# Sharing the one-hot slot matrices between Vector and Scalar, with re-timed statistics, norms, stores and powers

A Trainium2 kernel in raw Bass, reviewed for correctness before it was run.

## The reference

~~~python
import numpy as np
import jax
import jax.numpy as jnp
def _softmax(x, axis=-1):
    return jax.nn.softmax(x, axis=axis)
def _gelu(x):
    return jax.nn.gelu(x, approximate=True)
def _silu(x):
    return jax.nn.silu(x)
def _sigmoid(x):
    return jax.nn.sigmoid(x)
def _layernorm(x, axis=-1, eps=1e-05):
    m = jnp.mean(x, axis=axis, keepdims=True)
    v = jnp.var(x, axis=axis, keepdims=True)
    return (x - m) / jnp.sqrt(v + eps)
def _scatter_add(tgt, idx, src, axis=0):
    return tgt.at[idx].add(src)
def _segment_sum(src, seg, n):
    return jax.ops.segment_sum(src, seg, n)
kernel_name = 'mk_macaron_d1_jaxref_r8_aeec90'
def setup_inputs(seed: int=0):
    np.random.seed(seed)
    _w = jnp.asarray
    def _L0_attn_setup():
        import jax, jax.numpy as jnp
        import numpy as np
        B, L, D, P = (4, 512, 128, 32)
        EPS = 1e-08
        def _feature_map(x):
            return jax.nn.elu(x) + 1.0
        key = jax.random.key(seed)
        kx, kq, kk, kv, kp = jax.random.split(key, 5)
        x = jax.random.normal(kx, (B, L, D), dtype=jnp.float32)
        scale = 1.0 / np.sqrt(D)
        Wq = jax.random.uniform(kq, (D, D), jnp.float32, -scale, scale)
        Wk = jax.random.uniform(kk, (D, D), jnp.float32, -scale, scale)
        Wv = jax.random.uniform(kv, (D, D), jnp.float32, -scale, scale)
        g = jax.random.normal(kp, (D, P), dtype=jnp.float32)
        proj, _ = jnp.linalg.qr(g, mode='reduced')
        return {'x': x, 'Wq': Wq, 'Wk': Wk, 'Wv': Wv, 'proj': proj}
    _L0_attn_in = _L0_attn_setup()
    def _L0_ffn_setup():
        import jax, jax.numpy as jnp
        import numpy as np
        D_MODEL = 128
        D_FF = 512
        N_EXPERTS = 4
        key = jax.random.key(seed)
        ks = jax.random.split(key, 8)
        s_in = 1.0 / np.sqrt(D_MODEL)
        s_ff = 1.0 / np.sqrt(D_FF)
        x = jax.random.normal(ks[0], (4, 256, D_MODEL), dtype=jnp.float32)
        W1 = jax.random.uniform(ks[1], (N_EXPERTS, D_MODEL, D_FF), jnp.float32, -s_in, s_in)
        b1 = jax.random.uniform(ks[2], (N_EXPERTS, D_FF), jnp.float32, -s_in, s_in)
        W2 = jax.random.uniform(ks[3], (N_EXPERTS, D_FF, D_MODEL), jnp.float32, -s_ff, s_ff)
        b2 = jax.random.uniform(ks[4], (N_EXPERTS, D_MODEL), jnp.float32, -s_ff, s_ff)
        Wg = jax.random.uniform(ks[5], (D_MODEL, N_EXPERTS), jnp.float32, -s_in, s_in)
        bg = jax.random.uniform(ks[6], (N_EXPERTS,), jnp.float32, -s_in, s_in)
        return {'x': x, 'W1': W1, 'b1': b1, 'W2': W2, 'b2': b2, 'Wg': Wg, 'bg': bg}
    _L0_ffn_in = _L0_ffn_setup()
    _d = {'L0_attn_x': _L0_attn_in['x'], 'L0_attn_Wq': _L0_attn_in['Wq'], 'L0_attn_Wk': _L0_attn_in['Wk'], 'L0_attn_Wv': _L0_attn_in['Wv'], 'L0_attn_proj': _L0_attn_in['proj'], 'L0_ffn_W1': _L0_ffn_in['W1'], 'L0_ffn_b1': _L0_ffn_in['b1'], 'L0_ffn_W2': _L0_ffn_in['W2'], 'L0_ffn_b2': _L0_ffn_in['b2'], 'L0_ffn_Wg': _L0_ffn_in['Wg'], 'L0_ffn_bg': _L0_ffn_in['bg']}
    _x0 = _d['L0_attn_x']
    _d['L0_attn_x'] = jax.random.normal(jax.random.fold_in(jax.random.key(seed), 1), (2, 2048, 128), dtype=_x0.dtype)
    del _x0
    return _d
def reference(L0_attn_x, L0_attn_Wq, L0_attn_Wk, L0_attn_Wv, L0_attn_proj, L0_ffn_W1, L0_ffn_b1, L0_ffn_W2, L0_ffn_b2, L0_ffn_Wg, L0_ffn_bg):
    def _L0_attn_ref(x, Wq, Wk, Wv, proj):
        import jax, jax.numpy as jnp
        import numpy as np
        B, L, D, P = (4, 512, 128, 32)
        EPS = 1e-08
        def _feature_map(x):
            return jax.nn.elu(x) + 1.0
        q = jnp.einsum('bld,ed->ble', x, Wq)
        k = jnp.einsum('bld,ed->ble', x, Wk)
        v = jnp.einsum('bld,ed->ble', x, Wv)
        q_prime = _feature_map(q @ proj)
        k_prime = _feature_map(k @ proj)
        kv = jnp.einsum('blp,bld->bpd', k_prime, v)
        num = jnp.einsum('blp,bpd->bld', q_prime, kv)
        z = 1.0 / (jnp.sum(q_prime, axis=-1, keepdims=True) + EPS)
        return num * z
    def _L0_ffn_ref(x, W1, b1, W2, b2, Wg, bg):
        import jax, jax.numpy as jnp
        import numpy as np
        D_MODEL = 128
        D_FF = 512
        N_EXPERTS = 4
        gate_logits = jnp.einsum('bld,de->ble', x, Wg) + bg
        idx = jnp.argmax(jax.nn.softmax(gate_logits, axis=-1), axis=-1)
        h = jnp.einsum('bld,edf->belf', x, W1) + b1[None, :, None, :]
        h = jax.nn.gelu(h, approximate=False)
        y = jnp.einsum('belf,efd->beld', h, W2) + b2[None, :, None, :]
        onehot = jax.nn.one_hot(idx, N_EXPERTS, dtype=x.dtype)
        out = jnp.einsum('beld,ble->bld', y, onehot)
        return out
    x = L0_attn_x
    x = x + 0.5 * _L0_ffn_ref(_layernorm(x, axis=-1), L0_ffn_W1, L0_ffn_b1, L0_ffn_W2, L0_ffn_b2, L0_ffn_Wg, L0_ffn_bg)
    x = x + _L0_attn_ref(_layernorm(x, axis=-1), L0_attn_Wq, L0_attn_Wk, L0_attn_Wv, L0_attn_proj)
    x = x + 0.5 * _L0_ffn_ref(_layernorm(x, axis=-1), L0_ffn_W1, L0_ffn_b1, L0_ffn_W2, L0_ffn_b2, L0_ffn_Wg, L0_ffn_bg)
    return x
_drawn_inputs = setup_inputs
def setup_inputs(seed=0):
    import zlib
    import numpy as np
    out = dict(_drawn_inputs(seed))
    spreads = {}
    factors = {}
    for name, (base, spread) in spreads.items():
        noise = np.random.default_rng([zlib.crc32(name.encode()), seed]).standard_normal(out[name].shape)
        drawn = base * np.exp(spread * noise) if base else spread * noise
        out[name] = jnp.asarray(drawn.astype(out[name].dtype))
    for name, factor in factors.items():
        out[name] = (out[name] * factor).astype(out[name].dtype)
    return out
~~~

## The kernel before

This version passed the check below.

Parts that the change does not touch are left out, as marked.

~~~python
import concourse.bass as bass
from concourse import mybir
from contextlib import ExitStack
import itertools
class Stage:
    def __init__(self, sem):
        self.sem = sem
    def done(self, instruction):
        instruction.then_inc(self.sem, 1)
def need(eng, stage, j):
    if j >= 0:
        eng.wait_ge(stage.sem, j + 1)
class Chain:
    def __init__(self, eng, sem):
        self.eng, self.sem, self.n = eng, sem, 0
    def did(self, instruction, wait=True):
        instruction.then_inc(self.sem, 1)
        self.n += 1
        if wait:
            self.eng.wait_ge(self.sem, self.n)
def build(nc, x, wq, wk, wv, proj, w1, b1, w2, b2, wg, bg, out):
    f32, bf16, i32 = mybir.dt.float32, mybir.dt.bfloat16, mybir.dt.int32
    ALU, ACT, AX = mybir.AluOpType, mybir.ActivationFunctionType, mybir.AxisListType
    P = 128
    B, L, D = x.shape
    NE, _, F = w1.shape
    R = proj.shape[1]
    NC = F // P
    T = L // P
    V = T + NE - 1
    GS = 4
    NG = T // GS
    SW = F + NC + D
    WG = 96
    RW = D + 16
    VW = 20
    EPS_LN, EPS_Z = 1e-5, 1e-8
    BANK = 512
    NSLAB, NXN, NHT = 7, 8, 5
    CHUNK = 4
    XN = (4, 2)
# ... lines 42 to 44 left out
    rows0 = [nc.dram_tensor(f"rows0_{b}", (L, RW), f32, kind="Internal").ap() for b in range(B)]
    rows1 = [nc.dram_tensor(f"rows1_{b}", (L, RW), f32, kind="Internal").ap() for b in range(B)]
    rows0_v = [r.rearrange("(p t) c -> p t c", t=T) for r in rows0]
    rows1_v = [r.rearrange("(p t) c -> p t c", t=T) for r in rows1]
    with ExitStack() as ctx:
        def sb(name, shape, dt=f32):
            return ctx.enter_context(nc.sbuf_tensor(name, shape, dt))
        def several(name, shape, n, dt=f32):
            return [sb(f"{name}{i}", shape, dt) for i in range(n)]
        def sem(name):
            return ctx.enter_context(nc.semaphore(name))
        def stages(prefix, names):
            return {n: Stage(sem(f"s_{prefix}_{n}")) for n in names.split()}
        W1 = sb("W1", [P, NE * SW])
# ... lines 59 to 102 left out
        KQ = several("KQ", [P, 2, T * R], B)
        KM = several("KM", [P, 2, T * R], B)
        KR = sb("KR", [P, T * R])
        GT = sb("GT", [P, P])
        KV = sb("KV", [P, GS, D])
        KVg = sb("KVg", [P, GS, NE])
        LGX = several("LGX", [P, T, NE], B)
        lgn = sb("lgn", [P, NE, T])
        QT = sb("QT", [P, NG * P])
        DEN = sb("DEN", [P, T])
        DENE = sb("DENE", [P, T])
        Z = sb("Z", [P, T])
        lgm, lg, eq, pref, wh, wh3 = (sb(n, [P, NE, T]) for n in ("lgm", "lg", "eq", "pref", "wh", "wh3"))
        top, first, pos = (sb(n, [P, T]) for n in ("top", "first", "pos"))
        hot = sb("hot", [P, NE, T], bf16)
        cum = sb("cum", [P, NE * T])
        pos_i, tile_i, slot_i = (sb(n, [P, T], i32) for n in ("pos_i", "tile_i", "slot_i"))
        A1 = sb("A1", [P, T, T], bf16)
        AV = sb("AV", [P, T, 2, T], bf16)
        SL = sb("SL", [P, T, P], bf16)
        end_i, flo_i = sb("end_i", [P, NE - 1], i32), sb("flo_i", [P, NE - 1], i32)
        vis = sb("vis", [P, NE - 1])
        ge, ge2 = sb("ge", [P, NE - 1, VW]), sb("ge2", [P, NE - 1, VW])
        exf, qv, own = (sb(n, [P, VW]) for n in ("exf", "qv", "own"))
        tab = sb("tab", [P, 2, T])
        tok = sb("tok", [P, T])
        src = [several(f"src{f}_", [P, T], B, i32) for f in range(2)]
        v_slab, v_exp, v_row = ([several(f"{n}{f}_", [P, VW], B, i32) for f in range(2)] for n in ("v_slab", "v_exp", "v_row"))
        mask = [several(f"mask{f}_", [P, VW], B) for f in range(2)]
        U = several_psum(ctx, nc, "U", 3, BANK, f32)
        DN = several_psum(ctx, nc, "DN", 2, BANK, f32)
        TR, = several_psum(ctx, nc, "TR", 1, BANK, f32)
# ... lines 135 to 138 left out
        s_rows1 = [sem(f"s_rows1_{b}") for b in range(B)]
        s_const, s_constd = sem("s_const"), sem("s_constd")
        s_fold, s_foldd, s_warm, s_av = sem("s_fold"), sem("s_foldd"), sem("s_warm"), sem("s_av")
        s_slab = [sem(f"s_slab{k}") for k in range(NSLAB)]
        s_gather = [[sem(f"s_gather{b}_{t}") for t in range(T)] for b in range(B)]
        s_scatter, s_issued = sem("s_scatter"), sem("s_issued")
        s_dve = sem("s_dve")
        ln0 = stages("ln0", "ve rstd")
        fr = stages("fr", "xT xTs mm")
        rt = stages("rt", "lgn lgm a1 hot cnt cb sl inv tab visit src")
        ffn = stages("ffn", "norm xT xTs up hT down res out")
        sd = stages("sd", "xT xTs mm")
        la = stages("la", "ve rstd kq exp kr gt gts kv kvs qT qTs")
        lb = stages("lb", "num x2 ve rstd")
        block = ctx.enter_context(nc.Block(no_gpsimd_drain=True))
        def ph_of(f, b):
            return 2 * f + b
        def g_rows(f, b):
            return (G0, G1)[f][b]
        def row(f, b, t, lo=0, n=D):
            return g_rows(f, b)[:, t * RW + lo:t * RW + lo + n]
        def cols(b, lo, n, c):
            return G0[b][:, :].rearrange("p (t c) -> p t c", c=RW)[:, lo:lo + n, c]
        GROUPS = ((0, 1), (1, 1), (2, 1), (3, 1), (4, 1), (5, 1), (6, 2), (8, 2), (10, 2), (12, 2), (14, 2))
        GROUP_AT = (-4, -3, -2, -1, 0, 1, 2, 4, 6, 8, 10)
        NORM_LATE = (-5, -4, -3, -2, -1, 0, 1, 1, 2, 3, 4, 5, 6, 7, 8, 9)
        NORM_EARLY = (-5, -4, -3, -2, -1, 0, 0, 1, 1, 2, 2, 3, 3, 4, 5, 6)
        def groups_of(ph, v):
            return ([(ph, j) for j, at in enumerate(GROUP_AT) if at == v] +
                    [(ph + 1, j) for j, at in enumerate(GROUP_AT) if at + V == v and ph + 1 < 2 * B])
        def group(ph, j):
            return ph * len(GROUPS) + j
        def group_of_tile(k):
            ph, t = divmod(k, T)
            return group(ph, max(j for j, (first, _) in enumerate(GROUPS) if first <= t))
        def norms_of(ph, v):
            def at(p):
                return NORM_EARLY if p in (1, 2) else NORM_LATE
            return ([(ph, t) for t in range(T) if at(ph)[t] == v and (ph, v) != (0, 0)] +
                    [(ph + 1, t) for t in range(T) if ph + 1 < 2 * B and at(ph + 1)[t] + V == v])
        def tau(ph, t):
            return ph * T + t
        def chunk_ahead(s, lead):
            ph, v = divmod(s + lead, V)
            return (ph, v) if ph < 2 * B and v % CHUNK == 0 else None
        def loaded(eng, table, ph, lo, unit):
            f, b = divmod(ph, 2)
            _, values = nc.values_load_multi_w_load_instructions(
                table[f][b][0:1, lo:lo + CHUNK], engines=[eng.engine], min_val=0, max_val=(NE - 1) * unit,
                skip_runtime_bounds_check_because="DVE keeps experts within 0..NE-1 and tiles within 0..T-1")
            return [e.with_bounds(min_val=max(0, v - T + 1) * unit, max_val=min(NE - 1, v) * unit)
                    for v, e in zip(range(lo, V), values)]
        UP_LEAD, RES_LEAD, SLAB_LEAD = 3, 2, 5
        HOT0, HOT1 = 4, 8
        FIRST0, FIRST1 = HOT0 + 4, HOT1 + 4
        TURNS = (9, 12, 15)
        @block.sync
        def _(eng):
            H = T // 2
            w1_v = W1[:, :].rearrange("p (e k) -> p e k", e=NE)
            w2_v = W2[:, :].rearrange("p (c e d) -> p e c d", e=NE, d=D)
            def load_x(b, i):
                n = T // XN[b]
                eng.dma_start(X0[b][:, i * n:(i + 1) * n, :], x_b[b][:, i * n:(i + 1) * n, :]).then_inc(s_x[b][i], 16)
            def load_w2(e):
                eng.dma_start(w2_v[:, e, :, :], w2[e, :, :].rearrange("(c p) d -> p c d", p=P)).then_inc(s_w["w2"], 16)
            def store_x(b, h):
                for i in range(h * XN[b] // 2, (h + 1) * XN[b] // 2):
                    eng.wait_ge(s_x[b][i], 16)
                eng.dma_start(rows0_v[b][:, h * H:(h + 1) * H, 0:D], X0[b][:, h * H:(h + 1) * H, :]).then_inc(s_rows0[b], 16)
            def store_stats(b, h):
                need(eng, ln0["rstd"], 2 * b + h)
                eng.dma_start(rows0_v[b][:, h * H:(h + 1) * H, D:RW], MR0[b][:, h * H:(h + 1) * H, :]).then_inc(s_rows0[b], 16)
# ... lines 212 to 218 left out
            load_x(1, 1)
            store_stats(0, 0)
            load_w2(0)
            store_stats(0, 1)
            for e in range(1, NE):
                load_w2(e)
            def store_rows1(b, g):
                need(eng, lb["x2"], b * NG + g)
                need(eng, lb["rstd"], b * NG + g)
                need(eng, rt["src"], b)
                eng.dma_start(rows1_v[b][:, g * GS:(g + 1) * GS, :].rearrange("p t c -> p (t c)"),
                              G0[b][:, g * GS * RW:(g + 1) * GS * RW]).then_inc(s_rows1[b], 16)
            offs = {}
            def copy_slab(s):
                ph, v = divmod(s, V)
                if v % CHUNK == 0:
                    need(eng, rt["visit"], ph)
                    offs.update({ph * V + v + i: e for i, e in enumerate(loaded(eng, v_slab, ph, v, SW))})
                k = s % NSLAB
# ... lines 238 to 244 left out
                if s > 1:
                    need(eng, ffn["norm"], s - 1)
                copy_slab(s)
            store_x(1, 0)
            store_x(1, 1)
            for s in range(2 * B * V):
                ph, v = divmod(s, V)
                if s + SLAB_LEAD < 2 * B * V:
                    copy_slab(s + SLAB_LEAD)
                if ph == 0 and v in (3, 4):
                    store_stats(1, v - 3)
                if ph in (1, 2) and 6 <= v < 6 + NG:
                    store_rows1(ph - 1, v - 6)
        @block.gpsimd
        def _(eng):
            eng.memset(ident[:, :], 0.0).then_inc(s_const, 1)
            eng.memset(below[:, :], -1.0).then_inc(s_const, 1)
            eng.memset(neghalf[:, :], -0.5).then_inc(s_const, 1)
            eng.memset(mean_w[:, :], 1.0 / P).then_inc(s_const, 1)
            eng.memset(Wg[:, NE:WG], 0.0).then_inc(s_const, 1)
# ... lines 265 to 283 left out
            def pow_front(b, h):
                lo, hi = h * T // 2, (h + 1) * T // 2
                need(eng, ln0["ve"], 2 * b + h)
                ln0["rstd"].done(eng.tensor_tensor(MR0[b][:, lo:hi, 1], VE0[b][:, lo:hi], neghalf[:, lo:hi], ALU.pow))
            def pow_la(b, g):
                lo, hi = g * GS, (g + 1) * GS
                need(eng, la["ve"], b * NG + g)
# ... lines 291 to 302 left out
            def gather(f, b, t, second=False):
                if second:
                    next(count)
                else:
                    rested()
                if t == 0:
                    need(eng, rt["src"], ph_of(f, b))
                    if f == 0:
                        eng.wait_ge(s_rows0[b], 64)
                    else:
                        eng.wait_ge(s_rows1[b], 16 * NG)
                eng.indirect_dma_start(out=row(f, b, t, 0, RW), out_offset=None, in_=(rows0, rows1)[f][b],
                                       in_offset=bass.IndirectOffsetOnAxis(ap=src[f][b][:, t:t + 1], axis=0),
                                       engine_sem=issued.sem)\
                   .then_inc(s_gather[b][t], 16)
            def scatter(b, t, second=False):
                if second:
                    next(count)
                else:
                    rested()
                need(eng, ffn["out"], ph_of(1, b) * V + t + NE - 1)
                index = G1[b][:, t * RW + D + 2:t * RW + D + 3].bitcast(i32)
                eng.indirect_dma_start(out=out_rows, out_offset=bass.IndirectOffsetOnAxis(ap=index, axis=0),
                                       in_=row(1, b, t), in_offset=None, engine_sem=issued.sem).then_inc(s_scatter, 16)
            def begun(s):
                need(eng, ffn["out"], s - 1)
            def midway(s):
                need(eng, ffn["up"], min(s + UP_LEAD, 2 * B * V - 1))
            def attention_pow(ph, v):
                o = ph - 1
                if ph > 0 and v == 0:
                    pow_la(o, NG - 1)
                if ph > 0 and 4 <= v < 4 + NG:
                    pow_lb(o, v - 4)
                if ph < B and v in (7, 11, 15):
                    pow_la(ph, (v - 7) // GS)
            def place_tiles(r):
                need(eng, rt["a1"], r)
                need(eng, rt["inv"], r - 1)
                eng.tensor_tensor(AV[:, :, 1, :], A1[:, :, :], lane_f[:, 0:T].unsqueeze(2).to_broadcast([P, T, T]), ALU.mult)\
                   .then_inc(s_av, 1)
            def gather_first(f, b, s, k):
                gather(f, b, 3 * k // 2)
                if k % 2:
                    midway(s)
# ... lines 348 to 356 left out
            for v in range(V):
# ... lines 358 to 361 left out
                if v + EARLY0 < T:
                    gather(0, 0, v + EARLY0, second=v in (1, 2))
                if v == HOT0 + 2:
                    place_tiles(1)
                if v >= FIRST0:
                    gather(0, 1, v - FIRST0)
                attention_pow(0, v)
            for v in range(V):
                s = V + v
                attention_pow(1, v)
                begun(s)
                if v + NEXT0 < T:
                    gather(0, 1, v + NEXT0)
                if v == HOT1 + 2:
                    place_tiles(2)
                if v >= FIRST1:
                    gather_first(1, 0, s, v - FIRST1)
            for v in range(V):
                s = 2 * V + v
                attention_pow(2, v)
                begun(s)
                if v + NEXT1 < T:
                    gather(1, 0, v + NEXT1)
                if v == HOT1 + 2:
                    place_tiles(3)
                if 4 <= v < FIRST1:
                    scatter(0, v - 4)
                if v >= FIRST1:
                    gather(1, 1, 2 * (v - FIRST1))
                    gather(1, 1, 2 * (v - FIRST1) + 1, second=True)
            for v in range(V):
                s = 3 * V + v
                begun(s)
# ... lines 395 to 400 left out
                elif v == 5:
                    scatter(1, 0)
                    scatter(1, 1, second=True)
                else:
                    scatter(1, v - 4, second=(v % 2 == 1 or v > T))
            scatter(1, T - 1, second=True)
            eng.wait_ge(s_scatter, 16 * B * T)
        @block.vector
        def _(eng):
            chain = Chain(eng, s_dve)
            did = chain.did
            eng.wait_ge(s_const, 18)
            eng.memset(ones_b[:, :], 1.0).then_inc(s_constd, 1)
            eng.memset(zeros[:, :], 0.0).then_inc(s_constd, 1)
            eng.memset(Wkq[:, 2 * R + NE:WG], 0.0).then_inc(s_constd, 1)
            eng.tensor_copy(below_b[:, :], below[:, :]).then_inc(s_constd, 1)
            eng.tensor_copy(lane_b[:, :], lane_i[:, :]).then_inc(s_constd, 1)
            eng.tensor_copy(lane_f[:, :], lane_i[:, 0:VW]).then_inc(s_constd, 1)
            eng.tensor_copy(part1[:, :], part_i[:, :]).then_inc(s_constd, 1)
            eng.tensor_copy(exp_no[:, :, :], exp_no_i[:, :, :]).then_inc(s_constd, 1)
            eng.tensor_copy(q0[:, :], q0_i[:, :]).then_inc(s_constd, 1)
            eng.wait_ge(s_constd, 9)
            def front_stats(b, lo, hi):
                eng.wait_ge(s_x[b][lo * XN[b] // T], 16)
                for t in range(lo, hi):
                    did(eng.bn_stats(ST0[b][:, t, :], X0[b][:, t, :]), t == hi - 1)
            def front_variance(b, h):
                lo, hi = h * T // 2, (h + 1) * T // 2
                S = ST0[b]
                did(eng.tensor_tensor(rb_[:, lo:hi], S[:, lo:hi, 1], S[:, lo:hi, 4], ALU.subtract), False)
                did(eng.tensor_tensor(rc[:, lo:hi], S[:, lo:hi, 2], S[:, lo:hi, 5], ALU.add), False)
                did(eng.tensor_tensor(ra[:, lo:hi], S[:, lo:hi, 1], S[:, lo:hi, 4], ALU.add))
                did(eng.tensor_tensor(rd[:, lo:hi], rb_[:, lo:hi], rb_[:, lo:hi], ALU.mult), False)
                did(eng.tensor_scalar(MR0[b][:, lo:hi, 0], ra[:, lo:hi], 0.5, None, ALU.mult), False)
                did(eng.tensor_scalar(re[:, lo:hi], rc[:, lo:hi], 1.0 / D, EPS_LN, ALU.mult, ALU.add))
                ln0["ve"].done(eng.scalar_tensor_tensor(out=VE0[b][:, lo:hi], in0=rd[:, lo:hi], scalar=0.25,
                                                        in1=re[:, lo:hi], op0=ALU.mult, op1=ALU.add))
            def center_gate():
                eng.wait_ge(s_fold, 1)
                eng.tensor_tensor(Wg[:, 0:NE], Wg[:, 0:NE], TR[:, 0:NE], ALU.subtract).then_inc(s_foldd, 1)
            def center_qkv():
                eng.wait_ge(s_w["w3"], 48)
                did(eng.tensor_reduce(W3m[:, :], W3[:, :, :], AX.X, ALU.add))
                eng.scalar_tensor_tensor(out=W3[:, :, :], in0=W3m[:, :].unsqueeze(2).to_broadcast([P, 3, D]),
                                         scalar=-1.0 / D, in1=W3[:, :, :], op0=ALU.mult, op1=ALU.add)\
                   .then_inc(s_foldd, 1)
            def folded():
# ... lines 448 to 457 left out
            def route_hot(f, b):
# ... lines 459 to 463 left out
                else:
                    need(eng, lb["num"], b * NG + NG - 1)
                    did(eng.tensor_tensor(lgn[:, :, :], S2[:, 256:256 + NE * T].rearrange("p (t e) -> p e t", e=NE),
                                          over_e(Z), ALU.mult))
                    rt["lgn"].done(eng.tensor_tensor(lgn[:, :, :], lgn[:, :, :], LGX[b][:, :, :].rearrange("p t e -> p e t"),
                                                     ALU.add))
                    need(eng, rt["lgn"], b)
                    need(eng, lb["rstd"], b * NG + NG - 1)
                    logits, rstd = lgn[:, :, :], cols(b, 0, T, D + 1)
                rt["lgm"].done(eng.tensor_tensor(lgm[:, :, :], logits, rstd.unsqueeze(1).to_broadcast([P, NE, T]), ALU.mult))
                need(eng, rt["lgm"], ph)
                did(eng.tensor_tensor(lg[:, :, :], lgm[:, :, :], Bg[:, :].unsqueeze(2).to_broadcast([P, NE, T]), ALU.add))
                did(eng.tensor_reduce(top[:, :], te(lg), AX.X, ALU.max))
                did(eng.tensor_tensor(eq[:, :, :], lg[:, :, :], over_e(top), ALU.is_ge))
                did(eng.scalar_tensor_tensor(out=pref[:, :, :], in0=eq[:, :, :], scalar=-8.0, in1=exp_no[:, :, :],
                                             op0=ALU.mult, op1=ALU.add))
                did(eng.tensor_reduce(first[:, :], te(pref), AX.X, ALU.min))
                rt["hot"].done(eng.tensor_tensor(hot[:, :, :], pref[:, :, :], over_e(first), ALU.is_equal))
            def route_slots(f, b):
                ph = ph_of(f, b)
                need(eng, rt["cnt"], ph)
                did(eng.tensor_tensor_scan(cum[:, :], S2[:, 0:NE * T], zeros[:, :], 0.0, ALU.add, ALU.add))
                c3 = cum[:, :].rearrange("p (e t) -> p e t", e=NE)
                rt["cb"].done(eng.tensor_tensor(wh[:, :, :], c3, S2[:, 256:256 + NE * T].rearrange("p (e t) -> p e t", e=NE),
                                                ALU.add))
                need(eng, rt["cb"], ph)
                did(eng.tensor_tensor(wh3[:, :, :], wh[:, :, :], hot[:, :, :], ALU.mult), False)
                did(eng.tensor_copy(end_i[:, :], c3[:, 0:NE - 1, T - 1]))
                did(eng.tensor_reduce(pos[:, :], te(wh3), AX.X, ALU.add), False)
                did(eng.tensor_scalar(flo_i[:, :], end_i[:, :], 7, None, ALU.arith_shift_right))
                did(eng.tensor_copy(pos_i[:, :], pos[:, :]))
                did(eng.tensor_scalar(tile_i[:, :], pos_i[:, :], 7, None, ALU.arith_shift_right), False)
                did(eng.tensor_scalar(slot_i[:, :], pos_i[:, :], P - 1, None, ALU.bitwise_and))
                eng.wait_ge(s_av, 2 * ph)
                rt["a1"].done(eng.tensor_tensor(A1[:, :, :], tile_i[:, :].unsqueeze(2).to_broadcast([P, T, T]),
                                                lane_f[:, 0:T].unsqueeze(1).to_broadcast([P, T, T]), ALU.is_equal))
            def route_hots(c_lo, c_hi):
                for c in range(c_lo * GS, c_hi * GS, GS):
                    rt["sl"].done(eng.tensor_tensor(SL[:, c:c + GS, :],
                                                    slot_i[:, c:c + GS].unsqueeze(2).to_broadcast([P, GS, P]),
                                                    lane_b[:, :].unsqueeze(1).to_broadcast([P, GS, P]), ALU.is_equal))
            def route_visits(f, b):
                e_no = exp_no[:, 1:NE, 0]
                did(eng.scalar_tensor_tensor(out=vis[:, :], in0=flo_i[:, :], scalar=float(T - 1), in1=e_no, op0=ALU.min,
                                             op1=ALU.add))
                over_v = [P, NE - 1, VW]
                did(eng.tensor_tensor(ge[:, :, :], lane_f[:, :].unsqueeze(1).to_broadcast(over_v),
                                      vis[:, :].unsqueeze(2).to_broadcast(over_v), ALU.is_ge))
                did(eng.tensor_reduce(exf[:, :], ge[:, :, :].rearrange("p e v -> p v e"), AX.X, ALU.add))
                did(eng.scalar_tensor_tensor(out=qv[:, :], in0=exf[:, :], scalar=-float(P), in1=q0[:, :], op0=ALU.mult,
                                             op1=ALU.add), False)
                for table, unit in ((v_slab, SW), (v_exp, D), (v_row, RW)):
                    did(eng.tensor_scalar(table[f][b][:, :], exf[:, :], float(unit), None, ALU.mult), table is v_row)
                ends = cum[:, :].rearrange("p (e t) -> p e t", e=NE)[:, 0:NE - 1, T - 1]
                rt["visit"].done(eng.tensor_tensor(ge2[:, :, :], qv[:, :].unsqueeze(1).to_broadcast(over_v),
                                                   ends.unsqueeze(2).to_broadcast(over_v), ALU.is_ge))
                need(eng, rt["visit"], ph_of(f, b))
                did(eng.tensor_reduce(own[:, :], ge2[:, :, :].rearrange("p e v -> p v e"), AX.X, ALU.add))
                did(eng.tensor_tensor(own[:, :], own[:, :], exf[:, :], ALU.is_equal))
                did(eng.tensor_scalar(mask[f][b][:, :], own[:, :], 0.5, None, ALU.mult))
            def route_src(f, b):
                ph = ph_of(f, b)
                need(eng, rt["inv"], ph)
                rt["tab"].done(eng.tensor_copy(tab[:, :, :], S2[:, 0:2 * T].rearrange("p (c t) -> p c t", t=T)))
                need(eng, rt["tab"], ph)
                did(eng.scalar_tensor_tensor(out=tok[:, :], in0=tab[:, 0, :], scalar=float(T), in1=tab[:, 1, :],
                                             op0=ALU.mult, op1=ALU.add))
                rt["src"].done(eng.tensor_scalar(src[f][b][:, :], tok[:, :], -float(T), None, ALU.add))
            at = {}
            def load_rows(ph, v):
# ... lines 534 to 554 left out
            def finish(s):
# ... lines 556 to 563 left out
                ffn["out"].done(eng.scalar_tensor_tensor(out=r, in0=DN[s % 2][:, 0:D], scalar=mask[f][b][:, v:v + 1],
                                                         in1=r, op0=ALU.mult, op1=ALU.add))
            def la_stat(b, t):
                need(eng, ffn["out"], b * V + t + NE - 1)
                did(eng.bn_stats(ST1[b][:, t, :], row(0, b, t)), False)
            def la_variance(b, g):
                lo, hi = g * GS, (g + 1) * GS
                eng.wait_ge(s_dve, chain.n)
# ... lines 572 to 574 left out
            def la_scaled(b, g):
# ... lines 576 to 578 left out
                S = S1[:, 0:GS * WG].rearrange("p (t k) -> p t k", k=WG)
# ... lines 580 to 604 left out
            def la_kv(b):
                need(eng, la["kv"], b)
                need(eng, lb["num"], b * NG - 1)
                S = S2[:, P:P + D + NE]
                did(eng.tensor_tensor(KVg[:, :, :], S[:, D:D + NE].unsqueeze(1).to_broadcast([P, GS, NE]),
                                      blocks[:, :].unsqueeze(2).to_broadcast([P, GS, NE]), ALU.mult))
                la["kvs"].done(eng.tensor_tensor(KV[:, :, :], S[:, 0:D].unsqueeze(1).to_broadcast([P, GS, D]),
                                                 blocks[:, :].unsqueeze(2).to_broadcast([P, GS, D]), ALU.mult))
            def lb_x2(b, g):
                lo, hi = g * GS, (g + 1) * GS
                need(eng, lb["num"], b * NG + g)
                for t in range(lo, hi):
                    i = eng.scalar_tensor_tensor(out=row(0, b, t), in0=S1[:, (t - lo) * D:(t - lo + 1) * D],
                                                 scalar=Z[:, t:t + 1], in1=row(0, b, t), op0=ALU.mult, op1=ALU.add)
                lb["x2"].done(i)
                need(eng, lb["x2"], b * NG + g)
                for t in range(lo, hi):
                    did(eng.bn_stats(ST1[b][:, t, :], row(0, b, t)), t == hi - 1)
                for t in range(lo, hi):
                    did(eng.bn_aggr(row(0, b, t, D, 2), ST1[b][:, t, :]), t == hi - 1)
                lb["ve"].done(eng.tensor_scalar(VE2[b][:, lo:hi], cols(b, lo, GS, D + 1), EPS_LN, None, ALU.add))
            H = T // 2
            center_gate()
            front_stats(0, 0, GS)
            front_stats(0, GS, H)
            front_variance(0, 0)
            front_stats(0, H, H + GS)
            front_stats(0, H + GS, T)
            front_variance(0, 1)
            center_qkv()
            eng.wait_ge(s_w["bg"], 16)
            route_hot(0, 0)
            folded()
            route_slots(0, 0)
            route_hots(0, NG)
            route_src(0, 0)
            route_visits(0, 0)
            front_stats(1, 0, H)
            front_variance(1, 0)
            norm(0, 0)
            front_stats(1, H, H + GS)
            norm(0, 1)
            front_stats(1, H + GS, T)
            norm(0, 2)
# ... lines 649 to 654 left out
            for s in range(2 * B * V):
                ph, v = divmod(s, V)
                f, b = divmod(ph, 2)
                finish(s)
                if ph == 0 and v == 0:
                    norm(0, 5)
                for ahead in norms_of(ph, v):
                    norm(*ahead)
                if s + RES_LEAD < 2 * B * V:
                    residual(s + RES_LEAD)
                if (ahead := chunk_ahead(s, RES_LEAD + 1)):
                    load_rows(*ahead)
                if f == 0 and v >= NE:
                    la_stat(b, v - NE)
                if f == 0 and v in (7, 11, 15):
                    la_variance(b, (v - 7) // GS)
                if f == 0 and v - 1 in TURNS:
                    la_scaled(b, TURNS.index(v - 1))
                if f == 0 and v == 18:
                    la_features(b, 0, 2)
                if ph in (1, 2):
                    o = ph - 1
                    if v == 0:
                        la_stat(o, T - 1)
                        la_variance(o, NG - 1)
                        la_features(o, 2, 3)
                    if v == 1:
                        la_scaled(o, NG - 1)
                    if v == 2:
                        la_features(o, 3, 4)
# ... lines 685 to 690 left out
                        lb_x2(o, v - 4)
                if ph < B + 1:
                    r = (0, 1) if ph == 0 else (1, ph - 1)
                    hot_at = HOT0 if ph == 0 else HOT1
                    if v == hot_at:
                        route_hot(*r)
                    if v == hot_at + 1:
                        route_slots(*r)
                    if v == hot_at + 2:
                        route_hots(0, 2)
                    if v == hot_at + 3:
                        route_hots(2, 4)
                    if v == hot_at + 4:
                        route_src(*r)
                    if v == hot_at + 5:
                        route_visits(*r)
        @block.tensor
        def _(eng):
            def busy(n):
                for _ in range(n):
                    eng.matmul(TR[:, 0:P], ident[:, :], ident[:, :], start=True, stop=True)
# ... lines 712 to 718 left out
            def front_gate(k):
                b, g = divmod(k, NG)
                need(eng, fr["xTs"], k)
                need(eng, rt["lgm"], b - 1)
                for i in range(GS):
                    c = (g * GS + i) * NE
# ... lines 725 to 735 left out
            def counts(ph):
                need(eng, rt["hot"], ph)
                h = hot[:, :, :].rearrange("p e t -> p (e t)")
                eng.matmul(S2[:, 0:NE * T], ones_b[:, :], h, start=True, stop=True)
                rt["cnt"].done(eng.matmul(S2[:, 256:256 + NE * T], below_b[:, :], h, start=True, stop=True))
            def inverse(ph, c_lo, c_hi):
                if c_lo == 0:
                    need(eng, rt["cb"], ph)
                    eng.wait_ge(s_av, 2 * ph + 2)
                for t in range(c_lo * GS, c_hi * GS):
                    if t % GS == 0:
                        need(eng, rt["sl"], ph * NG + t // GS)
                    i = eng.matmul(S2[:, 0:2 * T], SL[:, t, :], AV[:, t, :, :].rearrange("p c t -> p (c t)"),
                                   start=(t == 0), stop=(t == T - 1))
                if c_hi == NG:
                    rt["inv"].done(i)
            expert_at = {}
            def load_visits(ph, v):
                need(eng, rt["visit"], ph)
                expert_at.update({ph * V + v + i: e for i, e in enumerate(loaded(eng, v_exp, ph, v, D))})
            def turn_in(ph, j):
# ... lines 757 to 897 left out
        def _(eng):
# ... lines 899 to 922 left out
                need(eng, sd["xT"], k)
                if k < 2:
                    need(eng, fr["mm"], 2 * NG - 1)
                need(eng, sd["mm"], k - 2)
                sd["xTs"].done(eng.activation(xTs[k % 2][:, :], S1[:, :], ACT.Copy))
            def place_lanes(r):
                need(eng, rt["a1"], r)
                need(eng, rt["inv"], r - 1)
                eng.activation(AV[:, :, 0, :], A1[:, :, :], ACT.Copy, scale=part1[:, 0:1]).then_inc(s_av, 1)
            def la_exp(b, g_lo, g_hi):
                for g in range(g_lo, g_hi):
                    lo, hi = g * GS * R, (g + 1) * GS * R
                    need(eng, la["kq"], b * NG + g)
                    la["exp"].done(eng.activation(KM[b][:, :, lo:hi], KM[b][:, :, lo:hi], ACT.Exp))
            def la_q(b):
                need(eng, la["qT"], b)
                need(eng, lb["num"], b * NG - 1)
                la["qTs"].done(eng.activation(QT[:, :], S1[:, :], ACT.Copy))
            for k in range(NG):
                front_copy(k)
            front_copy(NG)
            front_copy(NG + 1)
            place_lanes(0)
            front_copy(NG + 2)
            front_copy(NG + 3)
            copy_in(0, 0)
            copy_in(0, 1)
            gelu(0)
            copy_in(0, 2)
            gelu(1)
            copy_in(0, 3)
            gelu(2)
            for s in range(2 * B * V):
                ph, v = divmod(s, V)
                if ph in (1, 2) and v == 2:
                    la_exp(ph - 1, 3, 4)
                for ahead in groups_of(ph, v):
                    copy_in(*ahead)
                if s + UP_LEAD < 2 * B * V:
                    gelu(s + UP_LEAD)
                if ph < B and v in TURNS:
                    side_copy(ph * NG + TURNS.index(v))
                if ph < B + 1 and v == (HOT0 if ph == 0 else HOT1) + 2:
                    place_lanes(ph + 1)
                if ph < B and v == 17:
                    la_exp(ph, 0, 3)
                if ph in (1, 2):
                    o = ph - 1
                    if v == 0:
                        side_copy(o * NG + NG - 1)
                    if v == 3:
                        la_q(o)
def several_psum(ctx, nc, name, n, width, dt):
    return [ctx.enter_context(nc.psum_tensor(f"{name}{i}", [128, width], dt)) for i in range(n)]
_INS = ['L0_attn_x', 'L0_attn_Wq', 'L0_attn_Wk', 'L0_attn_Wv', 'L0_attn_proj',
        'L0_ffn_W1', 'L0_ffn_b1', 'L0_ffn_W2', 'L0_ffn_b2', 'L0_ffn_Wg', 'L0_ffn_bg']
def kernel(**inputs):
# ... lines 980 to 985 left out
    for name in _INS:
        a = _np.ascontiguousarray(inputs[name])
        arrays[f"in_{name}_dram"] = a
        args.append(nc.dram_tensor(f"in_{name}_dram", a.shape, _mybir.dt.from_np(a.dtype), kind="ExternalInput").ap())
    shape = arrays["in_L0_attn_x_dram"].shape
    args.append(nc.dram_tensor("out_0_dram", shape, _mybir.dt.float32, kind="ExternalOutput").ap())
    build(nc, *args)
    r = _run(nc, [arrays], core_ids=[0])
    return r.results[0]["out_0_dram"]
~~~

## The change

The change relieves the Vector engine during routing. Part of the one-hot slot matrix `SL` is now built on the Scalar engine as Relu(1 - |lane - slot|): one group of four tiles in the first routing round and two groups in each later round. Vector supplies the negated slots in `nslot`, and PE waits for each group on whichever engine built it. Norms, attention statistics, variance and scaling steps, one pair of statistics stores and the phase-2 powers are also moved to steps where their engines have more room.

~~~diff
--- before.py
+++ after.py
@@ -116,8 +116,10 @@
         top, first, pos = (sb(n, [P, T]) for n in ("top", "first", "pos"))
         hot = sb("hot", [P, NE, T], bf16)
         cum = sb("cum", [P, NE * T])
         pos_i, tile_i, slot_i = (sb(n, [P, T], i32) for n in ("pos_i", "tile_i", "slot_i"))
+        nslot, one = sb("nslot", [P, T]), sb("one", [P, 1])
+        away = sb("away", [P, GS, P], bf16)
         A1 = sb("A1", [P, T, T], bf16)
         AV = sb("AV", [P, T, 2, T], bf16)
         SL = sb("SL", [P, T, P], bf16)
         end_i, flo_i = sb("end_i", [P, NE - 1], i32), sb("flo_i", [P, NE - 1], i32)
@@ -144,9 +146,9 @@
         s_scatter, s_issued = sem("s_scatter"), sem("s_issued")
         s_dve = sem("s_dve")
         ln0 = stages("ln0", "ve rstd")
         fr = stages("fr", "xT xTs mm")
-        rt = stages("rt", "lgn lgm a1 hot cnt cb sl inv tab visit src")
+        rt = stages("rt", "lgn lgm a1 hot cnt cb neg sl away sla inv tab visit src")
         ffn = stages("ffn", "norm xT xTs up hT down res out")
         sd = stages("sd", "xT xTs mm")
         la = stages("la", "ve rstd kq exp kr gt gts kv kvs qT qTs")
         lb = stages("lb", "num x2 ve rstd")
@@ -161,9 +163,9 @@
             return G0[b][:, :].rearrange("p (t c) -> p t c", c=RW)[:, lo:lo + n, c]
         GROUPS = ((0, 1), (1, 1), (2, 1), (3, 1), (4, 1), (5, 1), (6, 2), (8, 2), (10, 2), (12, 2), (14, 2))
         GROUP_AT = (-4, -3, -2, -1, 0, 1, 2, 4, 6, 8, 10)
         NORM_LATE = (-5, -4, -3, -2, -1, 0, 1, 1, 2, 3, 4, 5, 6, 7, 8, 9)
-        NORM_EARLY = (-5, -4, -3, -2, -1, 0, 0, 1, 1, 2, 2, 3, 3, 4, 5, 6)
+        NORM_EARLY = (-5, -4, -3, -2, -1, 0, 0, 1, 1, 2, 2, 3, 4, 5, 7, 9)
         def groups_of(ph, v):
             return ([(ph, j) for j, at in enumerate(GROUP_AT) if at == v] +
                     [(ph + 1, j) for j, at in enumerate(GROUP_AT) if at + V == v and ph + 1 < 2 * B])
         def group(ph, j):
@@ -177,8 +179,17 @@
             return ([(ph, t) for t in range(T) if at(ph)[t] == v and (ph, v) != (0, 0)] +
                     [(ph + 1, t) for t in range(T) if ph + 1 < 2 * B and at(ph + 1)[t] + V == v])
         def tau(ph, t):
             return ph * T + t
+        def hots_of(r):
+            return NG - 1 if r == 0 else NG // 2
+        def far_hots(r, g):
+            return sum(NG - hots_of(i) for i in range(r)) + g - hots_of(r)
+        def need_hots(eng, r, g):
+            if g < hots_of(r):
+                need(eng, rt["sl"], sum(hots_of(i) for i in range(r)) + g)
+            else:
+                need(eng, rt["sla"], far_hots(r, g))
         def chunk_ahead(s, lead):
             ph, v = divmod(s + lead, V)
             return (ph, v) if ph < 2 * B and v % CHUNK == 0 else None
         def loaded(eng, table, ph, lo, unit):
@@ -191,8 +202,14 @@
         UP_LEAD, RES_LEAD, SLAB_LEAD = 3, 2, 5
         HOT0, HOT1 = 4, 8
         FIRST0, FIRST1 = HOT0 + 4, HOT1 + 4
         TURNS = (9, 12, 15)
+        VAR_AT = ((7, 11, 15), (7, 12, 15))
+        SCALED_AT = ((10, 13, 16), (10, 14, 16))
+        def stats_of(ph, v):
+            if ph == 1 and 8 <= v <= 12:
+                return range(GS, 2 * GS + 1) if v == 12 else ()
+            return (v - NE,) if v >= NE else ()
         @block.sync
         def _(eng):
             H = T // 2
             w1_v = W1[:, :].rearrange("p (e k) -> p e k", e=NE)
@@ -250,10 +267,10 @@
             for s in range(2 * B * V):
                 ph, v = divmod(s, V)
                 if s + SLAB_LEAD < 2 * B * V:
                     copy_slab(s + SLAB_LEAD)
-                if ph == 0 and v in (3, 4):
-                    store_stats(1, v - 3)
+                if ph == 0 and v in (7, 8):
+                    store_stats(1, v - 7)
                 if ph in (1, 2) and 6 <= v < 6 + NG:
                     store_rows1(ph - 1, v - 6)
         @block.gpsimd
         def _(eng):
@@ -333,10 +350,10 @@
                 if ph > 0 and v == 0:
                     pow_la(o, NG - 1)
                 if ph > 0 and 4 <= v < 4 + NG:
                     pow_lb(o, v - 4)
-                if ph < B and v in (7, 11, 15):
-                    pow_la(ph, (v - 7) // GS)
+                if ph < B and v in VAR_AT[ph]:
+                    pow_la(ph, VAR_AT[ph].index(v))
             def place_tiles(r):
                 need(eng, rt["a1"], r)
                 need(eng, rt["inv"], r - 1)
                 eng.tensor_tensor(AV[:, :, 1, :], A1[:, :, :], lane_f[:, 0:T].unsqueeze(2).to_broadcast([P, T, T]), ALU.mult)\
@@ -377,12 +394,12 @@
                 if v >= FIRST1:
                     gather_first(1, 0, s, v - FIRST1)
             for v in range(V):
                 s = 2 * V + v
-                attention_pow(2, v)
                 begun(s)
                 if v + NEXT1 < T:
                     gather(1, 0, v + NEXT1)
+                attention_pow(2, v)
                 if v == HOT1 + 2:
                     place_tiles(3)
                 if 4 <= v < FIRST1:
                     scatter(0, v - 4)
@@ -418,9 +435,10 @@
             eng.tensor_copy(lane_f[:, :], lane_i[:, 0:VW]).then_inc(s_constd, 1)
             eng.tensor_copy(part1[:, :], part_i[:, :]).then_inc(s_constd, 1)
             eng.tensor_copy(exp_no[:, :, :], exp_no_i[:, :, :]).then_inc(s_constd, 1)
             eng.tensor_copy(q0[:, :], q0_i[:, :]).then_inc(s_constd, 1)
-            eng.wait_ge(s_constd, 9)
+            eng.memset(one[:, :], 1.0).then_inc(s_constd, 1)
+            eng.wait_ge(s_constd, 10)
             def front_stats(b, lo, hi):
                 eng.wait_ge(s_x[b][lo * XN[b] // T], 16)
                 for t in range(lo, hi):
                     did(eng.bn_stats(ST0[b][:, t, :], X0[b][:, t, :]), t == hi - 1)
@@ -493,13 +511,14 @@
                 did(eng.tensor_scalar(flo_i[:, :], end_i[:, :], 7, None, ALU.arith_shift_right))
                 did(eng.tensor_copy(pos_i[:, :], pos[:, :]))
                 did(eng.tensor_scalar(tile_i[:, :], pos_i[:, :], 7, None, ALU.arith_shift_right), False)
                 did(eng.tensor_scalar(slot_i[:, :], pos_i[:, :], P - 1, None, ALU.bitwise_and))
+                rt["neg"].done(eng.tensor_scalar(nslot[:, :], slot_i[:, :], -1.0, None, ALU.mult))
                 eng.wait_ge(s_av, 2 * ph)
                 rt["a1"].done(eng.tensor_tensor(A1[:, :, :], tile_i[:, :].unsqueeze(2).to_broadcast([P, T, T]),
                                                 lane_f[:, 0:T].unsqueeze(1).to_broadcast([P, T, T]), ALU.is_equal))
-            def route_hots(c_lo, c_hi):
-                for c in range(c_lo * GS, c_hi * GS, GS):
+            def route_hots(r):
+                for c in range(0, hots_of(r) * GS, GS):
                     rt["sl"].done(eng.tensor_tensor(SL[:, c:c + GS, :],
                                                     slot_i[:, c:c + GS].unsqueeze(2).to_broadcast([P, GS, P]),
                                                     lane_b[:, :].unsqueeze(1).to_broadcast([P, GS, P]), ALU.is_equal))
             def route_visits(f, b):
@@ -635,9 +654,9 @@
             eng.wait_ge(s_w["bg"], 16)
             route_hot(0, 0)
             folded()
             route_slots(0, 0)
-            route_hots(0, NG)
+            route_hots(0)
             route_src(0, 0)
             route_visits(0, 0)
             front_stats(1, 0, H)
             front_variance(1, 0)
@@ -663,14 +682,16 @@
                 if s + RES_LEAD < 2 * B * V:
                     residual(s + RES_LEAD)
                 if (ahead := chunk_ahead(s, RES_LEAD + 1)):
                     load_rows(*ahead)
-                if f == 0 and v >= NE:
-                    la_stat(b, v - NE)
-                if f == 0 and v in (7, 11, 15):
-                    la_variance(b, (v - 7) // GS)
-                if f == 0 and v - 1 in TURNS:
-                    la_scaled(b, TURNS.index(v - 1))
+                if f == 0:
+                    for t in stats_of(ph, v):
+                        la_stat(b, t)
+                    for g in range(NG - 1):
+                        if v == VAR_AT[ph][g]:
+                            la_variance(b, g)
+                        if v == SCALED_AT[ph][g]:
+                            la_scaled(b, g)
                 if f == 0 and v == 18:
                     la_features(b, 0, 2)
                 if ph in (1, 2):
                     o = ph - 1
@@ -696,11 +717,9 @@
                         route_hot(*r)
                     if v == hot_at + 1:
                         route_slots(*r)
                     if v == hot_at + 2:
-                        route_hots(0, 2)
-                    if v == hot_at + 3:
-                        route_hots(2, 4)
+                        route_hots(ph + 1)
                     if v == hot_at + 4:
                         route_src(*r)
                     if v == hot_at + 5:
                         route_visits(*r)
@@ -743,9 +762,9 @@
                     need(eng, rt["cb"], ph)
                     eng.wait_ge(s_av, 2 * ph + 2)
                 for t in range(c_lo * GS, c_hi * GS):
                     if t % GS == 0:
-                        need(eng, rt["sl"], ph * NG + t // GS)
+                        need_hots(eng, ph, t // GS)
                     i = eng.matmul(S2[:, 0:2 * T], SL[:, t, :], AV[:, t, :, :].rearrange("p c t -> p (c t)"),
                                    start=(t == 0), stop=(t == T - 1))
                 if c_hi == NG:
                     rt["inv"].done(i)
@@ -928,8 +947,18 @@
             def place_lanes(r):
                 need(eng, rt["a1"], r)
                 need(eng, rt["inv"], r - 1)
                 eng.activation(AV[:, :, 0, :], A1[:, :, :], ACT.Copy, scale=part1[:, 0:1]).then_inc(s_av, 1)
+            def hots(r, g):
+                need(eng, rt["neg"], r)
+                need(eng, rt["inv"], r - 1)
+                k = far_hots(r, g)
+                need(eng, rt["sla"], k - 1)
+                for i in range(GS):
+                    n = eng.activation(away[:, i, :], lane_b[:, :], ACT.Abs, bias=nslot[:, g * GS + i:g * GS + i + 1])
+                rt["away"].done(n)
+                need(eng, rt["away"], k)
+                rt["sla"].done(eng.activation(SL[:, g * GS:(g + 1) * GS, :], away[:, :, :], ACT.Relu, bias=one[:, :], scale=-1.0))
             def la_exp(b, g_lo, g_hi):
                 for g in range(g_lo, g_hi):
                     lo, hi = g * GS * R, (g + 1) * GS * R
                     need(eng, la["kq"], b * NG + g)
@@ -941,8 +970,9 @@
             for k in range(NG):
                 front_copy(k)
             front_copy(NG)
             front_copy(NG + 1)
+            hots(0, NG - 1)
             place_lanes(0)
             front_copy(NG + 2)
             front_copy(NG + 3)
             copy_in(0, 0)
@@ -962,9 +992,12 @@
                     gelu(s + UP_LEAD)
                 if ph < B and v in TURNS:
                     side_copy(ph * NG + TURNS.index(v))
                 if ph < B + 1 and v == (HOT0 if ph == 0 else HOT1) + 2:
+                    hots(ph + 1, 2)
                     place_lanes(ph + 1)
+                if ph < B + 1 and v == (HOT0 if ph == 0 else HOT1) + 3:
+                    hots(ph + 1, 3)
                 if ph < B and v == 17:
                     la_exp(ph, 0, 3)
                 if ph in (1, 2):
                     o = ph - 1
~~~

## The check

The check is the build for the chip, then a run in the instruction-level simulator with its race detector on. The run must end, and the outputs must be finite and agree with the reference within bounds. The ways it can end:

A. it passes
B. a data race: two accesses to the same memory (SBUF, PSUM or DRAM) that nothing orders, a PSUM bank conflict among them
C. a semaphore race: a wait that different increments can meet, or an increment or clear that is not ordered with a wait and can change what the wait sees
D. deadlock or hang: instructions wait on each other for ever, whether the build finds the cycle, the simulator stops, or the run times out
E. NaN or inf turns up in an output or on the way
F. wrong values: finite, but they differ from the reference by more than the check allows
G. a read of memory that was never written or still holds another tile's data, or an access out of bounds
H. the build refuses the kernel: no space, an operand or instruction that the hardware rules do not allow, or a check of the builder such as low-precision accumulation
I. the chip stops the program with an error

## The review, before the run

**Counts for `SL`.** `hots_of` gives 3, 2, 2, 2 Vector groups.
- Vector's `sl` indices are 0-2, 3-4, 5-6 and 7-8. `need_hots` computes the same numbers.
- `far_hots` gives 0 for round 0, then 1-2, 3-4 and 5-6. Scalar calls `hots(0, NG - 1)`, then `hots(ph + 1, 2)` and `hots(ph + 1, 3)` for ph 0..2, in that order.
- All 16 round-group pairs have exactly one writer.

**Reuse of `SL`.** Scalar waits `need(eng, rt["inv"], r - 1)` before overwriting. Vector saw the same `inv` in `route_src`. Group 2 changes writer between rounds 0 and 1. That is ordered, because `inv` 0 follows PE's wait for `sl` 2.

**`nslot`.** The write follows a waited `did` on `slot_i`. Scalar waits `rt["neg"]`. The next overwrite comes after Vector saw the previous `inv`, which PE signals only after the last `sla` of that round. The Abs reads are therefore finished.

**`away`.** Writes wait for `sla` k-1 and Relu waits for `away` k. Only the last of four Abs increments. This relies on in-order completion, as `lb_x2` already does on Vector; the Trainium skill's PSUM page calls the ScalarE queue strict FIFO.

**Constants.** `one` is the tenth `s_constd` increment, and Vector waits for 10 before any routing. `neg` therefore orders `one` and `lane_b` for Scalar. A wait for 9 elsewhere would still cover the first nine, since the new memset comes last.

**Values.** Lanes and slots are 0..127, so the difference and its magnitude are exact in bf16. Relu gives 1 at distance 0 and 0 elsewhere. Bias columns are fp32 `[P, 1]`. The Trainium skill's page on activation LUTs lists relu, copy and abs as fillers in every table set.

**Statistics.** In phase 1, v = 8..11 do none and v = 12 does tiles 4..8; v = 13 resumes at 9, so no tile is lost.
- Tile 8 is final at visit 11.
- Variance of group 1 at v = 12 follows its statistics. Its power is at v = 12 on GpSimd and its scaling at v = 14, before the S1 turn at 15.
- Vector's step 12 has no norm and needs nothing GpSimd issues after that power.

**Norms.** The new `NORM_EARLY` is nowhere later than `NORM_LATE`, and nowhere earlier than the old table. Tiles 14 and 15 land at 7 and 9, before their group at 10. The gathers are issued earlier still.

**Stores.** `store_stats(1, ·)` at v = 7, 8 still reaches `s_rows0[1]` = 64. The gather at `FIRST0` = 8 waits for that. Sync must first pass `copy_slab(13)`, whose ring slot was last used by visit 6, so no cycle appears.

**Phase 2 on GpSimd.** `begun(s)` needs `out` s-1. Gathers of tiles 10..15 need neither the powers nor later Vector work. Scatters still follow the powers.

**Space.** About 1.1 KiB per partition and three semaphores are added. Visible buffers leave room in SBUF, and the visible semaphores are below the 256 on the core, of which some are reserved.

**Least trusted place.** PE's calls to `inverse(r, 2, 4)` are in omitted lines. The second half used to wait on Vector at `hot_at + 3`. It now waits on `hots(ph + 1, 3)`, which follows `gelu(s + UP_LEAD)` on Scalar.
- If PE ran that half in step `hot_at + 3` before `up(s + 3)`, the engines would wait on each other for ever.
- The first half already depended on `place_lanes`, which sits behind the same gelu one step earlier. If the halves run at +2 and +3, the passing version forces the first behind `up`, and the second presumably shares its position.
- If the second half runs at +4, it is safe anywhere in the step.
- GpSimd's `midway` also suggests that `up` comes early in a step.

A: 0.80, B: 0.04, C: 0.02, D: 0.07, E: 0.01, F: 0.02, G: 0.01, H: 0.02, I: 0.01

Forecast: A

## The result

The version passed the check. It also gave the right result on a Trainium2 chip.

## An earlier try

An earlier version of this change failed with a data race:

~~~text
RaceCondition: Single-core race (core 0)
WRITE(away) without proper synchronization with prior op READ(away) which is Activation instruction #76, but this WRITE is only synchronized with Activation instructions through #75.
Prior Instruction I-7519 : ACT Activation wait:S[s_away]>=2 out=[dt.bfloat16@SL_set+1024:[[2048, 128], [1, 512]]] in=[dt.bfloat16@away_set:[[512, 128], [1, 512]], dt.float32@one_set:[[1, 128], [1, 1]], -1, 0] func=ActivationFunctionType.Relu  update:S[s_rt_sla]++1
Current Instruction I-7531 : ACT Activation wait:S[s_rt_inv]>=1 out=[dt.bfloat16@away_set:[[512, 128], [1, 128]]] in=[dt.bfloat16@lane_b_set:[[128, 128], [1, 128]], dt.float32@nslot_set+12:[[16, 128], [1, 1]], 1, 0] func=ActivationFunctionType.Abs 
~~~

From that version to this one:

~~~diff
--- before.py
+++ after.py
@@ -134,26 +134,26 @@
         U = several_psum(ctx, nc, "U", 3, BANK, f32)
         DN = several_psum(ctx, nc, "DN", 2, BANK, f32)
         TR, = several_psum(ctx, nc, "TR", 1, BANK, f32)
         S1, S2 = several_psum(ctx, nc, "S", 2, BANK, f32)
         s_w = {n: sem("s_w_" + n) for n in ("w1", "w2", "b1", "b2", "wg", "bg", "w3", "pr")}
         s_x = [[sem(f"s_x{b}_{i}") for i in range(XN[b])] for b in range(B)]
         s_rows0 = [sem(f"s_rows0_{b}") for b in range(B)]
         s_rows1 = [sem(f"s_rows1_{b}") for b in range(B)]
         s_const, s_constd = sem("s_const"), sem("s_constd")
-        s_fold, s_foldd, s_warm, s_av, s_away = (sem(n) for n in ("s_fold", "s_foldd", "s_warm", "s_av", "s_away"))
+        s_fold, s_foldd, s_warm, s_av = sem("s_fold"), sem("s_foldd"), sem("s_warm"), sem("s_av")
         s_slab = [sem(f"s_slab{k}") for k in range(NSLAB)]
         s_gather = [[sem(f"s_gather{b}_{t}") for t in range(T)] for b in range(B)]
         s_scatter, s_issued = sem("s_scatter"), sem("s_issued")
         s_dve = sem("s_dve")
         ln0 = stages("ln0", "ve rstd")
         fr = stages("fr", "xT xTs mm")
-        rt = stages("rt", "lgn lgm a1 hot cnt cb neg sl sla inv tab visit src")
+        rt = stages("rt", "lgn lgm a1 hot cnt cb neg sl away sla inv tab visit src")
         ffn = stages("ffn", "norm xT xTs up hT down res out")
         sd = stages("sd", "xT xTs mm")
         la = stages("la", "ve rstd kq exp kr gt gts kv kvs qT qTs")
         lb = stages("lb", "num x2 ve rstd")
         block = ctx.enter_context(nc.Block(no_gpsimd_drain=True))
         def ph_of(f, b):
             return 2 * f + b
         def g_rows(f, b):
             return (G0, G1)[f][b]
@@ -176,23 +176,25 @@
         def norms_of(ph, v):
             def at(p):
                 return NORM_EARLY if p in (1, 2) else NORM_LATE
             return ([(ph, t) for t in range(T) if at(ph)[t] == v and (ph, v) != (0, 0)] +
                     [(ph + 1, t) for t in range(T) if ph + 1 < 2 * B and at(ph + 1)[t] + V == v])
         def tau(ph, t):
             return ph * T + t
         def hots_of(r):
             return NG - 1 if r == 0 else NG // 2
+        def far_hots(r, g):
+            return sum(NG - hots_of(i) for i in range(r)) + g - hots_of(r)
         def need_hots(eng, r, g):
             if g < hots_of(r):
                 need(eng, rt["sl"], sum(hots_of(i) for i in range(r)) + g)
             else:
-                need(eng, rt["sla"], sum(NG - hots_of(i) for i in range(r)) + g - hots_of(r))
+                need(eng, rt["sla"], far_hots(r, g))
         def chunk_ahead(s, lead):
             ph, v = divmod(s + lead, V)
             return (ph, v) if ph < 2 * B and v % CHUNK == 0 else None
         def loaded(eng, table, ph, lo, unit):
             f, b = divmod(ph, 2)
             _, values = nc.values_load_multi_w_load_instructions(
                 table[f][b][0:1, lo:lo + CHUNK], engines=[eng.engine], min_val=0, max_val=(NE - 1) * unit,
                 skip_runtime_bounds_check_because="DVE keeps experts within 0..NE-1 and tiles within 0..T-1")
             return [e.with_bounds(min_val=max(0, v - T + 1) * unit, max_val=min(NE - 1, v) * unit)
@@ -936,31 +938,31 @@
                     i = eng.activation(hT[s % NHT][:, c * P:(c + 1) * P], U[s % 3][:, c * P:(c + 1) * P], ACT.Gelu,
                                        bias=slab[s % NSLAB][:, F + c:F + c + 1])
                 ffn["hT"].done(i)
             def side_copy(k):
                 need(eng, sd["xT"], k)
                 if k < 2:
                     need(eng, fr["mm"], 2 * NG - 1)
                 need(eng, sd["mm"], k - 2)
                 sd["xTs"].done(eng.activation(xTs[k % 2][:, :], S1[:, :], ACT.Copy))
-            away_n = []
             def place_lanes(r):
                 need(eng, rt["a1"], r)
                 need(eng, rt["inv"], r - 1)
                 eng.activation(AV[:, :, 0, :], A1[:, :, :], ACT.Copy, scale=part1[:, 0:1]).then_inc(s_av, 1)
             def hots(r, g):
                 need(eng, rt["neg"], r)
                 need(eng, rt["inv"], r - 1)
+                k = far_hots(r, g)
+                need(eng, rt["sla"], k - 1)
                 for i in range(GS):
                     n = eng.activation(away[:, i, :], lane_b[:, :], ACT.Abs, bias=nslot[:, g * GS + i:g * GS + i + 1])
-                n.then_inc(s_away, 1)
-                away_n.append(g)
-                eng.wait_ge(s_away, len(away_n))
+                rt["away"].done(n)
+                need(eng, rt["away"], k)
                 rt["sla"].done(eng.activation(SL[:, g * GS:(g + 1) * GS, :], away[:, :, :], ACT.Relu, bias=one[:, :], scale=-1.0))
             def la_exp(b, g_lo, g_hi):
                 for g in range(g_lo, g_hi):
                     lo, hi = g * GS * R, (g + 1) * GS * R
                     need(eng, la["kq"], b * NG + g)
                     la["exp"].done(eng.activation(KM[b][:, :, lo:hi], KM[b][:, :, lo:hi], ACT.Exp))
             def la_q(b):
                 need(eng, la["qT"], b)
                 need(eng, lb["num"], b * NG - 1)
~~~

## Why

**`away` is the place that decided it.** One scratch tile of `GS` rows serves every call of `hots`. Abs fills it, Relu reads it, and the next call fills it again. Both directions need a wait, although both instructions run on the Scalar engine.

- Fill before read: only the last Abs increments, through `rt["away"].done(n)`, and Relu follows `need(eng, rt["away"], k)`.
- Read before refill: `need(eng, rt["sla"], k - 1)` stands before the four Abs.

**The earlier try lacked the second wait.** It raised a data race on `away`. The message can be placed by counting:

- The Relu writes `SL_set+1024`, which is tile 8 times 128, so it is group 2. It waits for `s_away` 2, so it belongs to the second `hots` call, `hots(1, 2)`.
- The Abs reads `nslot_set+12`, the first column of group 3, and waits for `s_rt_inv` 1, so it belongs to `hots(1, 3)`.

By the code, the first pair of calls is covered without the added wait. `hots(1, 2)` waits for `inv` 0, which PE signals after `need_hots` has waited for the Relu of `hots(0, 3)`. Between two calls of one round, `inv` orders nothing new.

In the passing version `far_hots(1, 3)` is (4 - 3) + 3 - 2 = 2. The Abs therefore waits until `sla` has 2 increments, one from each earlier call. A wait on `k - 2` would reopen the race by the same reading (not run).

**`SL` has one writer for each group and round.** `hots_of` is 3, 2, 2, 2. Vector writes 9 groups and Scalar writes 7, at `far_hots` 0 to 6 in call order. PE uses the same functions in `need_hots`. Reuse waits for `need(eng, rt["inv"], r - 1)` on Scalar. On Vector, `route_src` already waited for that `inv`. Leaving PE on `ph * NG + t // GS` would ask `sl` for more increments than the 9 it gets, and PE would hang (not run).

**`nslot` is reused safely.** Vector overwrites it in `route_slots` after it has seen the previous `inv`. PE gave that `inv` after the last `sla` of the round, and each Relu waits for its Abs. So all reads of the old values are over.

**`one` is ready.** Its memset is the tenth increment and Vector waits with `eng.wait_ge(s_constd, 10)`. Scalar waits for `neg`, which comes later on Vector.

**The numbers are exact.** Lanes and slots are integers from 0 to 127, so `away` in bf16 holds the distance without rounding. Relu of 1 minus the distance is exactly 1 at the slot and 0 elsewhere.

**The moved work keeps its producers.** In phase 1, step 12 takes tiles 4 to 8 and step 13 resumes at 9. `VAR_AT` and `SCALED_AT` drive Vector, and `VAR_AT` also drives GpSimd's `pow_la`, so both sides moved together. The later norms of tiles 14 and 15, at 7 and 9, still precede their copy at 10.

**Not settled.** No run shown left out any one of the re-timed steps, so their safety rests on reading and on the pass. The position of PE's calls of `inverse` is in omitted lines; the pass shows only that no hang arose there. Nothing shown says whether the kernel became faster.

## On a chip

The version also gave the right result on a Trainium2 chip, so the question is closed for that run, though nothing shown tells how often it was run or with which inputs. The Trainium skill's page on activation LUTs says that a function missing from the active table set writes wrong values without a fault; a simulator pass may leave that open, but the right chip result speaks against it here.

## The review in hindsight

The forecast was right. The step that decided it is in the `away` paragraph: "Writes wait for `sla` k-1 and Relu waits for `away` k." It checked the refill as well as the read, between instructions of one engine, and the refill is exactly the wait whose absence made the earlier try fail.

The count of `far_hots` as 0, 1-2, 3-4 and 5-6 in call order mattered just as much. It ties `k - 1` to the immediately preceding call, including the two calls of one round between which `inv` gives no order. The paragraph itself did not point out that this pair is the only kind which needs the added wait.

Naming PE's `inverse(r, 2, 4)` as the place of least trust was reasonable. The review worked out the condition for a cycle, and the lines that would settle it are left out. The pass confirms that the cycle does not occur.

## What to carry to other kernels

When a scratch tile serves repeated calls on one engine, look for two waits: one before the read and one before the next refill. The detector in the run above rejected the missing refill wait although both instructions were on the Scalar engine. Check each pair of successive calls separately: a wait carried by another engine's signal can cover the pair across a round and miss the pair inside it. When work is split between two engines, give writer and reader the same index function and count the increments for every round.
